# Two-layer relational GNN kernel with residual norms: sampled edge windows, one-hot matmul aggregation, hand-placed semaphores across five engines

A Trainium2 kernel in raw Bass, reviewed for correctness before it was run.

## The reference

~~~python
import numpy as np
import jax
import jax.numpy as jnp
def _softmax(x, axis=-1):
    return jax.nn.softmax(x, axis=axis)
def _gelu(x):
    return jax.nn.gelu(x, approximate=True)
def _silu(x):
    return jax.nn.silu(x)
def _sigmoid(x):
    return jax.nn.sigmoid(x)
def _layernorm(x, axis=-1, eps=1e-05):
    m = jnp.mean(x, axis=axis, keepdims=True)
    v = jnp.var(x, axis=axis, keepdims=True)
    return (x - m) / jnp.sqrt(v + eps)
def _scatter_add(tgt, idx, src, axis=0):
    return tgt.at[idx].add(src)
def _segment_sum(src, seg, n):
    return jax.ops.segment_sum(src, seg, n)
kernel_name = 'mk_gnn_resnorm_d2_gnn_r8_638852'
def setup_inputs(seed: int=0):
    np.random.seed(seed)
    _w = jnp.asarray
    def _rec_inputs():
        import jax
        import jax.numpy as jnp
        _gk = jax.random.key(seed)
        x = -0.000202 + 1 * jax.random.normal(jax.random.fold_in(_gk, 1), (6250, 128), jnp.float32)
        src = jax.random.randint(jax.random.fold_in(_gk, 2), (200000,), 0, 6250, jnp.int32)
        dst = jax.random.randint(jax.random.fold_in(_gk, 3), (200000,), 0, 6250, jnp.int32)
        _o = jnp.argsort(dst, stable=True)
        src = src[_o]
        dst = dst[_o]
        edge_type_200 = jax.random.randint(jax.random.fold_in(_gk, 13), (200000,), 0, 200, jnp.int32)
        return (x, src, dst, edge_type_200)
    x, src, dst, edge_type_200 = _rec_inputs()
    def _L0_gnn_setup():
        import jax, jax.numpy as jnp
        import numpy as np
        N, E, D, R = (6250, 100000, 128, 200)
        key = jax.random.key(seed)
        ks = jax.random.split(key, 8)
        h = jax.random.normal(ks[0], (N, D), jnp.float32)
        emb_rel = jax.random.normal(ks[1], (R, D), jnp.float32)
        loop_weight = jax.random.normal(ks[2], (D, D), jnp.float32) * 0.05
        attn_fc_w = jax.random.normal(ks[3], (D, 3 * D), jnp.float32) * 0.05
        attn_fc2_w = jax.random.normal(ks[4], (1, D), jnp.float32) * 0.05
        src = jax.random.randint(ks[5], (E,), 0, N)
        dst = jax.random.randint(ks[6], (E,), 0, N)
        etype = jax.random.randint(ks[7], (E,), 0, R)
        return {'h': h, 'emb_rel': emb_rel, 'loop_weight': loop_weight, 'attn_fc_w': attn_fc_w, 'attn_fc2_w': attn_fc2_w, 'src': src, 'dst': dst, 'etype': etype}
    _L0_gnn_all = _L0_gnn_setup()
    _L0_gnn_in = {k: v for k, v in _L0_gnn_all.items() if k in ('emb_rel', 'loop_weight', 'attn_fc_w', 'attn_fc2_w')}
    del _L0_gnn_all
    def _L1_gnn_setup():
        import jax, jax.numpy as jnp
        import numpy as np
        N_NODES = 12500
        N_EDGES = 80000
        N_RELS = 200
        D = 128
        RRELU_SLOPE = (1.0 / 8.0 + 1.0 / 3.0) / 2.0
        def rrelu(x):
            return jnp.where(x >= 0, x, x * RRELU_SLOPE)
        def _layer(h, e_h, src, dst, iso_mask, norm, W_r, W_sl, W_el):
            self_msg = jnp.where(iso_mask[:, None], h @ W_el, h @ W_sl)
            msg = (e_h + h[src]) @ W_r
            agg = jax.ops.segment_sum(msg, dst, num_segments=h.shape[0])
            return rrelu(agg * norm + self_msg)
        key = jax.random.key(seed)
        ks = jax.random.split(key, 12)
        inp = {'ent_embed': jax.random.normal(ks[0], (N_NODES, D), dtype=jnp.float32), 'rel_embed': jax.random.normal(ks[1], (N_RELS, D), dtype=jnp.float32), 'norm': jax.random.uniform(ks[2], (N_NODES, 1), dtype=jnp.float32), 'src': jax.random.randint(ks[3], (N_EDGES,), 0, N_NODES), 'dst': jax.random.randint(ks[4], (N_EDGES,), 0, N_NODES), 'rel_id': jax.random.randint(ks[5], (N_EDGES,), 0, N_RELS)}
        scale = 1.0 / np.sqrt(D)
        for i, name in enumerate(['W_r1', 'W_sl1', 'W_el1', 'W_r2', 'W_sl2', 'W_el2']):
            inp[name] = jax.random.uniform(ks[6 + i], (D, D), dtype=jnp.float32, minval=-scale, maxval=scale)
        return inp
    _L1_gnn_all = _L1_gnn_setup()
    _L1_gnn_in = {k: v for k, v in _L1_gnn_all.items() if k in ('rel_embed', 'W_r1', 'W_sl1', 'W_el1', 'W_r2', 'W_sl2', 'W_el2')}
    del _L1_gnn_all
    return {'x': x, 'src': src, 'dst': dst, 'edge_type_200': edge_type_200, 'L0_gnn_emb_rel': _L0_gnn_in['emb_rel'], 'L0_gnn_loop_weight': _L0_gnn_in['loop_weight'], 'L0_gnn_attn_fc_w': _L0_gnn_in['attn_fc_w'], 'L0_gnn_attn_fc2_w': _L0_gnn_in['attn_fc2_w'], 'L1_gnn_rel_embed': _L1_gnn_in['rel_embed'], 'L1_gnn_W_r1': _L1_gnn_in['W_r1'], 'L1_gnn_W_sl1': _L1_gnn_in['W_sl1'], 'L1_gnn_W_el1': _L1_gnn_in['W_el1'], 'L1_gnn_W_r2': _L1_gnn_in['W_r2'], 'L1_gnn_W_sl2': _L1_gnn_in['W_sl2'], 'L1_gnn_W_el2': _L1_gnn_in['W_el2']}
def reference(x, src, dst, edge_type_200, L0_gnn_emb_rel, L0_gnn_loop_weight, L0_gnn_attn_fc_w, L0_gnn_attn_fc2_w, L1_gnn_rel_embed, L1_gnn_W_r1, L1_gnn_W_sl1, L1_gnn_W_el1, L1_gnn_W_r2, L1_gnn_W_sl2, L1_gnn_W_el2):
    import jax
    import jax.numpy as jnp
    def _L0_gnn_ref(h, emb_rel, loop_weight, attn_fc_w, attn_fc2_w, src, dst, etype):
        import jax, jax.numpy as jnp
        import numpy as np
        N, E, D, R = (6250, 100000, 128, 200)
        num_nodes = h.shape[0]
        Ws, Wd, Wr = jnp.split(attn_fc_w, 3, axis=1)
        hs = h[src]
        a = hs @ Ws.T + h[dst] @ Wd.T + emb_rel[etype] @ Wr.T
        e = jax.nn.leaky_relu((a @ attn_fc2_w.T)[:, 0], 0.01)
        m = jax.ops.segment_max(e, dst, num_segments=num_nodes)
        w = jnp.exp(e - m[dst])
        denom = jax.ops.segment_sum(w, dst, num_segments=num_nodes)
        alpha = w / denom[dst]
        agg = jax.ops.segment_sum(alpha[:, None] * hs, dst, num_segments=num_nodes)
        deg = jax.ops.segment_sum(jnp.ones_like(e), dst, num_segments=num_nodes)
        agg = jnp.where(deg[:, None] > 0, agg, h)
        return agg + h @ loop_weight
    def _L1_gnn_ref(ent_embed, rel_embed, norm, src, dst, rel_id, W_r1, W_sl1, W_el1, W_r2, W_sl2, W_el2):
        import jax, jax.numpy as jnp
        import numpy as np
        N_NODES = 12500
        N_EDGES = 80000
        N_RELS = 200
        D = 128
        RRELU_SLOPE = (1.0 / 8.0 + 1.0 / 3.0) / 2.0
        def rrelu(x):
            return jnp.where(x >= 0, x, x * RRELU_SLOPE)
        def _layer(h, e_h, src, dst, iso_mask, norm, W_r, W_sl, W_el):
            self_msg = jnp.where(iso_mask[:, None], h @ W_el, h @ W_sl)
            msg = (e_h + h[src]) @ W_r
            agg = jax.ops.segment_sum(msg, dst, num_segments=h.shape[0])
            return rrelu(agg * norm + self_msg)
        num_nodes = ent_embed.shape[0]
        e_h = rel_embed[rel_id]
        in_deg = jax.ops.segment_sum(jnp.ones_like(dst), dst, num_segments=num_nodes)
        iso_mask = in_deg == 0
        h = ent_embed
        for W_r, W_sl, W_el in [(W_r1, W_sl1, W_el1), (W_r2, W_sl2, W_el2)]:
            h = _layer(h, e_h, src, dst, iso_mask, norm, W_r, W_sl, W_el)
        return h
    deg = jnp.maximum(jax.ops.segment_sum(jnp.ones(dst.shape, jnp.float32), dst, num_segments=6250), 1.0)
    deg_isqrt = deg ** (-0.5)
    x = _layernorm(x + _L0_gnn_ref(x, L0_gnn_emb_rel, L0_gnn_loop_weight, L0_gnn_attn_fc_w, L0_gnn_attn_fc2_w, src, dst, edge_type_200), axis=-1)
    x = _layernorm(x + _L1_gnn_ref(x, L1_gnn_rel_embed, deg_isqrt[:, None], src, dst, edge_type_200, L1_gnn_W_r1, L1_gnn_W_sl1, L1_gnn_W_el1, L1_gnn_W_r2, L1_gnn_W_sl2, L1_gnn_W_el2), axis=-1)
    return x
_drawn_inputs = setup_inputs
def setup_inputs(seed=0):
    import zlib
    import numpy as np
    out = dict(_drawn_inputs(seed))
    spreads = {}
    factors = {}
    for name, (base, spread) in spreads.items():
        noise = np.random.default_rng([zlib.crc32(name.encode()), seed]).standard_normal(out[name].shape)
        drawn = base * np.exp(spread * noise) if base else spread * noise
        out[name] = jnp.asarray(drawn.astype(out[name].dtype))
    for name, factor in factors.items():
        out[name] = (out[name] * factor).astype(out[name].dtype)
    return out
~~~

## The kernel

A first version; none has passed the check yet.

The kernel computes an attention GNN layer, a layer norm, a two-step relational GNN and a second layer norm. It handles 50 tiles of 125 nodes. Sampled prefix counts of the sorted `dst` give each tile a start in the edge list, and windows of 4352 edges are gathered by indirect DMA. Each window is aggregated with one-hot matmuls, and a running maximum keeps the edge softmax stable. All ordering is explicit: one semaphore chain for VectorE dependencies, and seeded counters for double-buffered banks and windows.

~~~python
from contextlib import ExitStack, contextmanager
import concourse.bass as bass
from concourse import mybir
F32 = mybir.dt.float32
BF16 = mybir.dt.bfloat16
I32 = mybir.dt.int32
ALU = mybir.AluOpType
ACT = mybir.ActivationFunctionType
AX = mybir.AxisListType.X
P = 128
N, D, R, E = 6250, 128, 200, 200000
TN = 125
NT = N // TN
PAIRS = NT // 2
C = 34
HC = C // 2
WIN = C * P
SAMP = 32
EP = 125
EW = E // EP
NS = EW // SAMP
NBMAX = -(-E // WIN)
PADW = -(-(NBMAX * WIN + WIN) // P)
PAD = P * PADW
NODST = 16383.0
HW = 132
GRP = 4
NG = -(-C // GRP)
L0_LINKS = 35
SLOPE = (1.0 / 8.0 + 1.0 / 3.0) / 2.0
EPS = 1e-5
assert EP * EW == E and NS * SAMP == EW and NT * TN == N and PAIRS * 2 == NT
class Chain:
    def __init__(self, eng, sem, passed):
        self.passed = passed
        self.eng, self.sem, self.base, self.count = eng, sem, 0, 0
    def link(self, ins):
        ins.then_inc(self.sem, 1)
        self.count += 1
        self.eng.wait_ge(self.sem, self.base + self.count)
    def link_alone(self, ins):
        self.link(ins)
        self.eng.nop().then_inc(self.passed, 1)
    @contextmanager
    def turns(self, turn, each, turns):
        outer = self.base + self.count
        self.base, self.count = outer + turn * each, 0
        yield
        assert self.count == each, (self.count, each)
        self.base, self.count = outer + turns * each, 0
def build(nc, x, src, dst, etype, emb_rel, loop_w, fc_w, fc2_w, rel_emb, W_r, W_sl, W_el, out):
    ctx = ExitStack()
    with ctx:
        def sb(name, shape, dt=F32):
            return ctx.enter_context(nc.sbuf_tensor(name, shape, dt))
        def sem(name):
            return ctx.enter_context(nc.semaphore(name))
        def dram(name, shape, dt):
            return nc.dram_tensor(name, shape, dt, kind="Internal").ap()
        srcp, dstp, etp = (dram(n, (E + PAD,), I32) for n in ("src_padded", "dst_padded", "etype_padded"))
        table = [dram("rows0", (N, HW), F32), dram("rows1", (N, D), F32), dram("rows2", (N, D), F32)]
        xs = sb("xs", [P, NT, HW])
        res = sb("res", [P, NT, D])
        ys = sb("ys", [P, NT, D])
        erel = sb("erel", [P, NT, D])
        ssd = sb("ssd", [P, NT, 2])
        mv = sb("mv", [P, NT, 2])
        rstd = sb("rstd", [P, NT])
        degs = sb("degs", [P, NT])
        norm = sb("norm", [P, NT])
        iso = sb("iso", [P, NT])
        niso = sb("niso", [P, NT])
        rows = sb("rows", [P, 2, C, HW])
        srcw = sb("srcw", [P, 2, C], I32)
        dstw = sb("dstw", [P, 2, C], I32)
        etw = sb("etw", [P, 2, C], I32)
        etf = sb("etf", [P, C])
        dl = sb("dl", [P, C])
        rv = sb("rv", [P, C])
        u = sb("u", [P, C])
        up = sb("up", [P, C])
        z = sb("z", [P, C + 1])
        z2 = sb("z2", [P, C])
        wexp = sb("wexp", [P, C + 1])
        hot = sb("hot", [P, C, P])
        hotb = sb("hotb", [P, C, P], BF16)
        hotT = sb("hotT", [P, C, P], BF16)
        toh = sb("toh", [P, C, R], BF16)
        gmax = sb("gmax", [P, NG])
        bmax = sb("bmax", [P, 1])
        mrun = sb("mrun", [P, 2])
        mold = sb("mold", [P, 4])
        bm = sb("bm", [P, 2])
        bmr = sb("bmr", [P, 2, 2])
        bm3 = sb("bm3", [P, 3, 2], BF16)
        look = sb("look", [P, C, 2])
        acc = sb("acc", [P, 2, HW])
        cacc = sb("cacc", [P, 2, R])
        cT = sb("cT", [P, 2, P])
        fin = sb("fin", [P, 8])
        stat = sb("stat", [P, 6])
        agg = sb("agg", [P, D])
        aggT = sb("aggT", [P, P])
        tmp = sb("tmp", [P, 2, D])
        stage = sb("stage", [P, 2, D])
        nT = sb("nT", [P, 2, P])
        iota_i = sb("iota_i", [P, 256], I32)
        iota = sb("iota", [P, 256])
        iotab = sb("iotab", [P, 256], BF16)
        thr_i = sb("thr_i", [P, NT + 1], I32)
        thr = sb("thr", [P, NT + 1])
        jw_i = sb("jw_i", [P, NBMAX], I32)
        jw = sb("jw", [P, NBMAX])
        later = sb("later", [P, NBMAX])
        ident = sb("ident", [P, P])
        ones = sb("ones", [P, P])
        w2 = sb("w2", [P, 1])
        v3 = sb("v3", [P, 3])
        rrow = sb("rrow", [P, R])
        relr = sb("relr", [P, 2, D])
        wr = sb("wr", [P, 2, D])
        wself = sb("wself", [P, 2, 2 * D])
        epst = sb("epst", [P, 1])
        plan = sb("plan", [P, 64])
        plan2 = sb("plan2", [P, 64])
        plan_i = sb("plan_i", [1, 64], I32)
        part = sb("part", [P, NT + 2])
        lows = sb("lows", [P, 4])
        low = sb("low", [P, 2])
        padz = hot[:, :, :].rearrange("p a b -> p (a b)").bitcast(I32)
        early = hotb[:, :, :].rearrange("p a b -> p (a b)").bitcast(F32)
        wfc, vrb, embT, wloop = early[:, 0:384], early[:, 384:512], early[:, 512:712], early[:, 712:842]
        embr = early[:, 842:1098].rearrange("p (a f) -> p a f", a=2)
        scr = rows[:, :, :, :].rearrange("p s a b -> p (s a b)")
        dall = scr[:, 5696:5696 + 2 * EW].bitcast(I32)
        bank = [ctx.enter_context(nc.psum_tensor(f"bank{i}", [P, 512], F32)) for i in range(8)]
        S = {}
        def s(name):
            if name not in S:
                S[name] = sem(name)
            return S[name]
        for name in ("xs_zero ld_w loads_x ld_dst ld_next out_stored pads edges iotas consts plan nb_ready v3_ready vrb_ready vsd emb_t emb_c rrow_ps "
                     "part_ready cnt_ps lowT low_ps low_in low_c dve_seq dve_passed pool_passed pool_c "
                     "x_ready xt_ready mx_done mt_done bm_ready lk_ready d_ready w_ready oh_ready mask_ready wm_ready "
                     "acc_ready c_ready cc_ready ct_ready ctc_ready er_ready er_done st_out").split():
            s(name)
        win = [sem(f"win{p}") for p in range(2)]
        win_free = [sem(f"win_free{p}") for p in range(2)]
        gath = [[sem(f"gath{p}{j}") for j in range(2)] for p in range(2)]
        lay = [{n: sem(f"{n}_{k}") for n in ("hot_ready", "acc_ready", "s_ready", "sT_ready", "sTc_ready", "o_ready")}
               | {"win": [sem(f"win_{k}{p}") for p in range(2)],
                  "win_free": [sem(f"win_free_{k}{p}") for p in range(2)],
                  "gath": [[sem(f"gath_{k}{p}{j}") for j in range(2)] for p in range(2)]} for k in range(2)]
        ph = [{n: sem(f"{n}_ph{k}") for n in ("nsrc", "staged", "tp", "xt", "mp", "nd", "var", "rs", "stored")} for k in range(3)]
        block = ctx.enter_context(nc.Block())
        def windows(eng, nb):
            @contextmanager
            def loop():
                with eng.Fori(0, PAIRS) as i:
                    with eng.Fori(0, nb) as b:
                        yield i, b, i * nb + b
            return loop()
        def at(t, q, i):
            return t[:, bass.ds(2 * i + q, 1), :].rearrange("p a f -> p (a f)")
        def window_list(a, start):
            return a[bass.ds(start, WIN)].rearrange("(p c) -> p c", c=C)
        @block.sync
        def _(sp):
            sp.dma_start(dall[0:EP, 0:EW], dst.rearrange("(p e) -> p e", p=EP)).then_inc(s("ld_dst"), 16)
            sp.wait_ge(s("xs_zero"), 1)
            sp.dma_start(xs[0:TN, :, 0:D], x.rearrange("(t p) f -> p t f", p=TN)).then_inc(s("loads_x"), 16)
            for a, b in ((src, srcp), (dst, dstp), (etype, etp)):
                sp.dma_start(b[0:E].rearrange("(p e) -> p e", p=EP), a.rearrange("(p e) -> p e", p=EP)).then_inc(s("edges"), 16)
            sp.wait_ge(s("pads"), 1)
            sp.dma_start(srcp[E:E + PAD].rearrange("(p e) -> p e", p=P), padz[:, 0:PADW]).then_inc(s("edges"), 16)
            sp.dma_start(etp[E:E + PAD].rearrange("(p e) -> p e", p=P), padz[:, 0:PADW]).then_inc(s("edges"), 16)
            sp.wait_ge(s("pads"), 2)
            sp.dma_start(dstp[E:E + PAD].rearrange("(p e) -> p e", p=P), padz[:, PADW:2 * PADW]).then_inc(s("edges"), 16)
            sp.wait_ge(s("edges"), 96)
            sp.dma_start(dall[0:EP, EW:2 * EW], dstp[1:E + 1].rearrange("(p e) -> p e", p=EP)).then_inc(s("ld_next"), 16)
            sp.wait_ge(ph[0]["nd"], NT + 2)
            sp.dma_start(table[0].rearrange("(t p) f -> p t f", p=TN), xs[0:TN, :, :]).then_inc(ph[0]["stored"], 16)
            sp.wait_ge(s("nb_ready"), 1)
            nb = sp.value_load(plan_i[0:1, NT:NT + 1], min_val=1, max_val=NBMAX)
            def load_windows(win, free):
                with windows(sp, nb) as (i, b, n):
                    for p in range(2):
                        first = sp.value_load(plan_i[0:1, bass.ds(2 * i + p, 1)], min_val=0, max_val=E)
                        sp.wait_ge(free[p], n + 1)
                        for a, w in ((srcp, srcw), (dstp, dstw), (etp, etw)):
                            sp.dma_start(w[:, p, :], window_list(a, first + b * WIN)).then_inc(win[p], 16)
            load_windows(win, win_free)
            for k in range(2):
                sp.wait_ge(ph[k + 1]["nsrc"], NT)
                sp.dma_start(table[k + 1].rearrange("(t p) f -> p t f", p=TN),
                             (xs[0:TN, :, 0:D] if k == 0 else ys[0:TN, :, :])).then_inc(ph[k + 1]["stored"], 16)
                load_windows(lay[k]["win"], lay[k]["win_free"])
            sp.wait_ge(s("st_out"), 1)
            sp.dma_start(out.rearrange("(t p) f -> p t f", p=TN), ys[0:TN, :, :]).then_inc(s("out_stored"), 16)
            sp.wait_ge(s("out_stored"), 16)
        @block.gpsimd
        def _(pool):
            pool.memset(padz[:, 0:PADW], 0).then_inc(s("pads"), 1)
            pool.memset(padz[:, PADW:2 * PADW], int(NODST)).then_inc(s("pads"), 1)
            pool.iota(iota_i[:], [[1, 256]], base=0, channel_multiplier=0).then_inc(s("iotas"), 1)
            pool.iota(thr_i[:], [[TN, NT + 1]], base=0, channel_multiplier=0).then_inc(s("iotas"), 1)
            pool.iota(jw_i[:], [[WIN, NBMAX]], base=0, channel_multiplier=0).then_inc(s("iotas"), 1)
            pool.memset(ident[:], 0.0).then_inc(s("pool_c"), 1)
            pool.wait_ge(s("pool_c"), 1)
            pool.affine_select(out=ident[:], in_=ident[:], compare_op=ALU.not_equal, fill=1.0, base=0,
                               pattern=[[-1, P]], channel_multiplier=1).then_inc(s("consts"), 1)
            for p in range(2):
                pool.nop().then_inc(win_free[p], 1)
                for k in range(2):
                    pool.nop().then_inc(lay[k]["win_free"][p], 1)
            for k in range(3):
                pool.nop().then_inc(ph[k]["tp"], 2)
            def stage_rows(k, source):
                with pool.Fori(0, PAIRS) as i:
                    for q in range(2):
                        if k > 0:
                            pool.wait_ge(ph[k]["nsrc"], 2 * i + q + 1)
                        pool.wait_ge(ph[k]["tp"], 2 * i + q + 1)
                        pool.tensor_copy(stage[:, q, :], source[:, bass.ds(2 * i + q, 1), 0:D].rearrange("p a f -> p (a f)"))\
                            .then_inc(ph[k]["staged"], 1)
            pool.wait_ge(s("loads_x"), 16)
            stage_rows(0, xs)
            pool.wait_ge(s("nb_ready"), 1)
            nb = pool.value_load(plan_i[0:1, NT:NT + 1], min_val=1, max_val=NBMAX)
            def gather(tab, width, stored, win, gath, n0):
                pool.wait_ge(stored, 16)
                with windows(pool, nb) as (i, b, n):
                    for p in range(2):
                        pool.wait_ge(win[p], (n + 1) * 48)
                        pool.nop().then_inc(s("pool_passed"), 1)
                        for c in range(C):
                            pool.indirect_dma_start(
                                out=rows[:, p, c, 0:width], out_offset=None, in_=tab,
                                in_offset=bass.IndirectOffsetOnAxis(ap=srcw[:, p, c:c + 1], axis=0)
                            ).then_inc(gath[p][c // HC], 16)
            gather(table[0], HW, ph[0]["stored"], win, gath, 0)
            for k in range(2):
                stage_rows(k + 1, xs if k == 0 else ys)
                gather(table[k + 1], D, ph[k + 1]["stored"], lay[k]["win"], lay[k]["gath"], k + 1)
        @block.scalar
        def _(act):
            for d_, s_ in ((wfc[:], fc_w), (embr[0:P, 0, :], emb_rel[0:P]), (embr[0:R - P, 1, :], emb_rel[P:R]),
                           (relr[0:P, 0, :], rel_emb[0:P]), (relr[0:R - P, 1, :], rel_emb[P:R]),
                           (wloop[:, 0:D], loop_w), (wr[:, 0, :], W_r[0]), (wr[:, 1, :], W_r[1]),
                           (wself[:, 0, 0:D], W_el[0]), (wself[:, 0, D:2 * D], W_sl[0]),
                           (wself[:, 1, 0:D], W_el[1]), (wself[:, 1, D:2 * D], W_sl[1]),
                           (w2[:], fc2_w.rearrange("a k -> k a"))):
                act.dma_start(d_, s_).then_inc(s("ld_w"), 16)
            act.dma_start(plan2[0:1, 60:61], fc2_w[0:1, 0:1]).then_inc(s("ld_w"), 16)
            act.wait_ge(s("nb_ready"), 1)
            nb = act.value_load(plan_i[0:1, NT:NT + 1], min_val=1, max_val=NBMAX)
            def node_phase(k):
                with act.Fori(0, PAIRS) as i:
                    for q in range(2):
                        act.wait_ge(ph[k]["tp"], 2 * i + q + 3)
                        act.activation(nT[:, q, :], bank[q][:, 0:P], ACT.Copy).then_inc(ph[k]["xt"], 1)
            node_phase(0)
            with windows(act, nb) as (i, b, n):
                for p in range(2):
                    t = 2 * n + p
                    for g in range(NG):
                        w = min(GRP, C - g * GRP)
                        act.wait_ge(s("mx_done"), t * NG + g + 3)
                        act.activation(hotT[:, g * GRP:g * GRP + w, :],
                                       bank[g % 2][:, 0:w * P].rearrange("p (c e) -> p c e", e=P),
                                       ACT.Sign).then_inc(s("mt_done"), 1)
                    act.wait_ge(s("d_ready"), t + 1)
                    act.activation(wexp[:], z[:], ACT.Exp).then_inc(s("w_ready"), 1)
                    act.wait_ge(s("ct_ready"), t + 1)
                    act.activation(cT[:, 0, :], bank[5][:, 0:P], ACT.Copy).then_inc(s("ctc_ready"), 1)
                    act.activation(cT[0:R - P, 1, :], bank[5][0:R - P, P:2 * P], ACT.Copy).then_inc(s("ctc_ready"), 1)
                    act.wait_ge(s("er_ready"), t + 1)
                    act.activation(at(erel, p, i), bank[6][:, 0:D], ACT.Copy).then_inc(s("er_done"), 1)
            for k in range(2):
                if k == 0:
                    act.wait_ge(ph[1]["var"], 2)
                    act.activation(rstd[:], mv[:, :, 1], ACT.Sqrt, bias=epst[:, 0:1]).then_inc(ph[1]["rs"], 1)
                    act.activation(norm[:], degs[:], ACT.Sqrt).then_inc(ph[1]["rs"], 1)
                node_phase(k + 1)
                L = lay[k]
                with windows(act, nb) as (i, b, n):
                    for p in range(2):
                        act.wait_ge(L["sT_ready"], 2 * n + p + 1)
                        act.activation(aggT[:], bank[5][:, 0:P], ACT.Copy).then_inc(L["sTc_ready"], 1)
            act.wait_ge(ph[0]["var"], 1)
            act.activation(rstd[:], mv[:, :, 1], ACT.Sqrt, bias=epst[:, 0:1]).then_inc(ph[0]["rs"], 1)
        @block.tensor
        def _(pe):
            pe.wait_ge(s("consts"), 2)
            pe.wait_ge(s("part_ready"), 1)
            pe.matmul(bank[7][0:1, 0:NT + 2], ones[0:EP, 0:1], part[0:EP, :], start=True, stop=True).then_inc(s("cnt_ps"), 1)
            pe.wait_ge(s("ld_w"), 16 * 14)
            for j in range(3):
                m = pe.matmul(bank[4][:, j:j + 1], wfc[:, j * D:(j + 1) * D], w2[:, 0:1], start=True, stop=True)
            m.then_inc(s("v3_ready"), 1)
            pe.transpose(bank[5][:, 0:P], embr[:, 0, :], ident[:])
            pe.transpose(bank[5][:, P:R], embr[0:R - P, 1, :], ident[0:R - P, 0:R - P]).then_inc(s("emb_t"), 1)
            pe.wait_ge(s("vrb_ready"), 1)
            pe.matmul(bank[6][:, 0:R], vrb[:], embT[:], start=True, stop=True).then_inc(s("rrow_ps"), 1)
            def node_phase(k, rhs, width):
                with pe.Fori(0, PAIRS) as i:
                    for q in range(2):
                        pe.wait_ge(ph[k]["staged"], 2 * i + q + 1)
                        pe.transpose(bank[q][:, 0:P], stage[:, q, :], ident[:]).then_inc(ph[k]["tp"], 1)
                    for q in range(2):
                        pe.wait_ge(ph[k]["xt"], 2 * i + q + 1)
                        pe.wait_ge(ph[k]["nd"], 2 * i + q + 1)
                        pe.matmul(bank[2 + q][:, 0:width], nT[:, q, :], rhs, start=True, stop=True).then_inc(ph[k]["mp"], 1)
            pe.wait_ge(s("vsd"), 1)
            pe.wait_ge(s("loads_x"), 16)
            node_phase(0, wloop[:], D + 2)
            pe.wait_ge(s("lowT"), 1)
            pe.transpose(bank[4][0:1, 0:P], lows[:, 0:1], ident[:]).then_inc(s("low_ps"), 1)
            pe.wait_ge(s("low_in"), 1)
            pe.matmul(bank[4][:, 256:257], ones[0:1, :], lows[0:1, 2:3], start=True, stop=True).then_inc(s("low_ps"), 1)
            pe.wait_ge(s("nb_ready"), 1)
            nb = pe.value_load(plan_i[0:1, NT:NT + 1], min_val=1, max_val=NBMAX)
            with windows(pe, nb) as (i, b, n):
                for p in range(2):
                    t = 2 * n + p
                    for g in range(NG):
                        w = min(GRP, C - g * GRP)
                        pe.wait_ge(s("x_ready"), t * NG + g + 1)
                        pe.wait_ge(s("mx_done"), t * NG + g + 1)
                        pe.wait_ge(s("mt_done"), t * NG + g + 1)
                        for c in range(g * GRP, g * GRP + w):
                            m = pe.transpose(bank[g % 2][:, (c % GRP) * P:(c % GRP + 1) * P], hot[:, c, :], ident[:])
                        m.then_inc(s("xt_ready"), 1)
                    pe.wait_ge(s("bm_ready"), t + 1)
                    pe.wait_ge(s("mt_done"), t * NG + NG + 2)
                    for c in range(C):
                        m = pe.matmul(bank[2][:, 6 * c:6 * c + 6], hotT[:, c, :], bm3[:, :, :], start=True, stop=True)
                    m.then_inc(s("lk_ready"), 1)
                    for c in range(C):
                        if c % HC == 0:
                            pe.wait_ge(s("oh_ready"), 2 * t + c // HC + 1)
                        pe.wait_ge(s("mask_ready"), t * C + c + 1)
                        m = pe.matmul(bank[4][:, 0:R], hotb[:, c, :], toh[:, c, :], start=(c == 0), stop=(c == C - 1))
                    m.then_inc(s("c_ready"), 1)
                    for c in range(C):
                        pe.wait_ge(s("wm_ready"), t * C + c + 1)
                        m = pe.matmul(bank[3][:, 0:D + 2], hot[:, c, :], rows[:, p, c, 0:D + 2], start=(c == 0), stop=(c == C - 1))
                    m.then_inc(s("acc_ready"), 1)
                    pe.wait_ge(s("cc_ready"), t + 1)
                    pe.transpose(bank[5][:, 0:P], cacc[:, p, 0:P], ident[:])
                    pe.transpose(bank[5][0:R - P, P:2 * P], cacc[:, p, P:R], ident[:]).then_inc(s("ct_ready"), 1)
                    pe.wait_ge(s("ctc_ready"), 2 * t + 2)
                    pe.matmul(bank[6][:, 0:D], cT[:, 0, :], relr[:, 0, :], start=True, stop=False)
                    pe.matmul(bank[6][:, 0:D], cT[0:R - P, 1, :], relr[0:R - P, 1, :], start=False, stop=True).then_inc(s("er_ready"), 1)
            for k in range(2):
                node_phase(k + 1, wself[:, k, :], 2 * D)
                L = lay[k]
                with windows(pe, nb) as (i, b, n):
                    for p in range(2):
                        t = 2 * n + p
                        for c in range(C):
                            if c % HC == 0:
                                pe.wait_ge(L["gath"][p][c // HC], (n + 1) * (16 * HC))
                            pe.wait_ge(L["hot_ready"], t * C + c + 1)
                            m = pe.matmul(bank[3 + p][:, 0:D], hot[:, c, :], rows[:, p, c, 0:D], start=(c == 0), stop=(c == C - 1))
                        m.then_inc(L["acc_ready"], 1)
                        pe.wait_ge(L["s_ready"], t + 1)
                        pe.transpose(bank[5][:, 0:P], agg[:], ident[:]).then_inc(L["sT_ready"], 1)
                        pe.wait_ge(L["sTc_ready"], t + 1)
                        pe.matmul(bank[6][:, 0:D], aggT[:], wr[:, k, :], start=True, stop=True).then_inc(L["o_ready"], 1)
        @block.vector
        def _(v):
            ch = Chain(v, s("dve_seq"), s("dve_passed"))
            link, link_alone = ch.link, ch.link_alone
            v.memset(xs[96:P, :, :], 0.0).then_inc(s("xs_zero"), 1)
            v.memset(ones[:], 1.0).then_inc(s("consts"), 1)
            v.memset(epst[:], EPS)
            v.memset(later[:], 1.0)
            v.memset(acc[:], 0.0)
            v.memset(cacc[:], 0.0)
            v.memset(mrun[:], 0.0)
            v.memset(lows[:], 0.0)
            v.memset(cT[:], 0.0)
            link(v.memset(part[:], 0.0))
            v.memset(later[:, 0:1], 0.0)
            v.wait_ge(s("iotas"), 3)
            v.tensor_copy(iota[:], iota_i[:])
            v.tensor_copy(iotab[:], iota_i[:])
            v.tensor_copy(jw[:], jw_i[:])
            link(v.tensor_copy(thr[:], thr_i[:]))
            v.wait_ge(s("ld_dst"), 16)
            smp = scr[0:EP, 0:NS]
            cmp = scr[0:EP, 64:64 + (NT + 1) * NS].rearrange("p (t m) -> p t m", m=NS)
            link(v.tensor_copy(smp, dall[0:EP, 0:EW:SAMP]))
            link(v.tensor_tensor(cmp, scr[0:EP, 0:NS][:, None, :].broadcast_to([EP, NT + 1, NS]),
                                 thr[0:EP, :][:, :, None].broadcast_to([EP, NT + 1, NS]), ALU.is_lt))
            link(v.tensor_reduce(part[0:EP, 0:NT + 1], cmp, AX, ALU.add))
            v.wait_ge(s("ld_next"), 16)
            viol = scr[0:EP, 4096:4096 + EW]
            link(v.tensor_tensor(viol, dall[0:EP, 0:EW], dall[0:EP, EW:2 * EW], ALU.is_gt))
            v.tensor_reduce(part[0:EP, NT + 1:NT + 2], viol, AX, ALU.add).then_inc(s("part_ready"), 1)
            v.wait_ge(s("cnt_ps"), 1)
            cnt, base, need = plan[0:1, 0:NT + 2], plan2[0:1, 0:NT], plan[0:1, 0:NT]
            link(v.tensor_copy(plan[0:1, 0:NT + 2], bank[7][0:1, 0:NT + 2]))
            link(v.tensor_scalar(plan2[0:1, 56:57], plan[0:1, NT + 1:NT + 2], 0.0, None, ALU.is_equal))
            link(v.tensor_scalar(base, plan[0:1, 0:NT], float(SAMP), -float(SAMP), ALU.mult, ALU.add))
            link(v.tensor_scalar(base, base, 0.0, plan2[0:1, 56:57], ALU.max, ALU.mult))
            v.tensor_scalar(plan2[0:1, 57:58], plan2[0:1, 56:57], -2.0 * E, 2.0 * E, ALU.mult, ALU.add)
            link(v.scalar_tensor_tensor(part[0:1, 0:NT], plan[0:1, 1:NT + 1], float(SAMP), base, ALU.mult, ALU.subtract))
            link(v.tensor_reduce(plan2[0:1, 58:59], part[0:1, 0:NT], AX, ALU.max))
            link(v.tensor_tensor(plan2[0:1, 59:60], plan2[0:1, 58:59], plan2[0:1, 57:58], ALU.max))
            link(v.tensor_scalar(part[0:1, 0:NBMAX], jw[0:1, :], plan2[0:1, 59:60], None, ALU.is_lt))
            link(v.tensor_reduce(plan2[0:1, NT:NT + 1], part[0:1, 0:NBMAX], AX, ALU.add))
            v.tensor_copy(plan_i[0:1, 0:NT + 1], plan2[0:1, 0:NT + 1]).then_inc(s("nb_ready"), 1)
            v.wait_ge(s("nb_ready"), 1)
            nb = v.value_load(plan_i[0:1, NT:NT + 1], min_val=1, max_val=NBMAX)
            v.wait_ge(s("v3_ready"), 1)
            link(v.tensor_copy(v3[:], bank[4][:, 0:3]))
            v.wait_ge(s("emb_t"), 1)
            v.tensor_copy(wloop[:, D:D + 2], v3[:, 0:2]).then_inc(s("vsd"), 1)
            link(v.tensor_copy(embT[:], bank[5][:, 0:R]))
            v.tensor_scalar(vrb[:], ones[:], v3[:, 2:3], None, ALU.mult).then_inc(s("vrb_ready"), 1)
            v.wait_ge(s("rrow_ps"), 1)
            link(v.tensor_copy(rrow[:], bank[6][:, 0:R]))
            v.wait_ge(s("loads_x"), 16)
            v.memset(ssd[:], 0.0)
            v.memset(xs[:, :, D + 1:D + 2], 1.0)
            link(v.memset(xs[:, :, D + 2:HW], 0.0))
            for k in range(3):
                v.nop().then_inc(ph[k]["nd"], 2)
            v.nop().then_inc(s("mx_done"), 2)
            v.nop().then_inc(s("mt_done"), 2)
            with v.Fori(0, PAIRS) as i:
                for q in range(2):
                    v.wait_ge(ph[0]["mp"], 2 * i + q + 1)
                    v.tensor_tensor(at(res, q, i), xs[:, bass.ds(2 * i + q, 1), 0:D].rearrange("p a f -> p (a f)"),
                                    bank[2 + q][:, 0:D], ALU.add)
                    v.tensor_copy(at(ssd, q, i), bank[2 + q][:, D:D + 2])
                    v.tensor_copy(xs[:, bass.ds(2 * i + q, 1), D:D + 1].rearrange("p a f -> p (a f)"),
                                  bank[2 + q][:, D:D + 1]).then_inc(ph[0]["nd"], 1)
            v.wait_ge(ph[0]["nd"], NT + 2)
            v.tensor_reduce(lows[:, 0:1], ssd[:, :, 0], AX, ALU.min).then_inc(s("lowT"), 1)
            v.tensor_reduce(lows[0:1, 3:4], rrow[0:1, :], AX, ALU.min)
            v.wait_ge(s("low_ps"), 1)
            link(v.tensor_reduce(lows[0:1, 1:2], bank[4][0:1, 0:P], AX, ALU.min))
            v.tensor_tensor(lows[0:1, 2:3], lows[0:1, 1:2], lows[0:1, 3:4], ALU.add).then_inc(s("low_in"), 1)
            v.wait_ge(s("low_ps"), 2)
            link(v.tensor_copy(low[:, 0:1], bank[4][:, 256:257]))
            link(v.tensor_scalar(low[:, 1:2], low[:, 0:1], -1.0, None, ALU.add))
            LINKS = 2 * L0_LINKS
            with windows(v, nb) as (i, b, n), ch.turns(n, LINKS, nb * PAIRS):
                for p in range(2):
                    t = 2 * n + p
                    v.wait_ge(win[p], (n + 1) * 48)
                    v.tensor_copy(etf[:], etw[:, p, :])
                    link(v.tensor_scalar(dl[:], dstw[:, p, :], thr[:, bass.ds(2 * i + p, 1)], None, ALU.subtract))
                    for c in range(C):
                        r = v.scalar_tensor_tensor(toh[:, c, :], iota[:, 0:R], etf[:, c:c + 1], rrow[:],
                                                   ALU.is_equal, ALU.mult, accum_out=rv[:, c:c + 1])
                    link(r)
                    for j in range(2):
                        v.wait_ge(gath[p][j], (n + 1) * (16 * HC))
                        cs = slice(j * HC, (j + 1) * HC)
                        link(v.tensor_tensor(u[:, cs], rows[:, p, cs, D], rv[:, cs], ALU.add))
                        link(v.tensor_scalar(up[:, cs], u[:, cs], low[:, 0:1], 1.0, ALU.subtract, ALU.add))
                    def reduce_group(g):
                        w = min(GRP, C - g * GRP)
                        v.wait_ge(s("xt_ready"), t * NG + g + 1)
                        return v.tensor_reduce(gmax[:, g:g + 1], bank[g % 2][:, 0:w * P], AX, ALU.max).then_inc(s("mx_done"), 1)
                    for g in range(NG):
                        for c in range(g * GRP, min(C, g * GRP + GRP)):
                            r = v.tensor_scalar(hot[:, c, :], iota[:, 0:P], dl[:, c:c + 1], up[:, c:c + 1],
                                                ALU.is_equal, ALU.mult)
                        r.then_inc(s("x_ready"), 1)
                        if g >= 1:
                            reduce_group(g - 1)
                    reduce_group(NG - 1)
                    v.wait_ge(s("mx_done"), t * NG + NG + 2)
                    bt = ssd[:, bass.ds(2 * i + p, 1), 1:2].rearrange("p a f -> p (a f)")
                    first = later[:, bass.ds(b, 1)]
                    def max_of(o, top):
                        link(v.scalar_tensor_tensor(mold[:, 2:3], top, low[:, 1:2], bt, ALU.add, ALU.add))
                        link(v.scalar_tensor_tensor(o, mold[:, 2:3], 0.01, mold[:, 2:3], ALU.mult, ALU.max))
                    link(v.tensor_reduce(bmax[:], gmax[:], AX, ALU.max))
                    max_of(mold[:, 0:1], mrun[:, p:p + 1])
                    link(v.scalar_tensor_tensor(mrun[:, p:p + 1], mrun[:, p:p + 1], first, bmax[:], ALU.mult, ALU.max))
                    max_of(bm[:, 1:2], mrun[:, p:p + 1])
                    v.nop().then_inc(s("dve_passed"), 1)
                    link(v.tensor_copy(bm[:, 0:1], bt))
                    link(v.tensor_copy(bm3[:, 0, :], bm[:]))
                    link(v.tensor_tensor(bmr[:, 0, :], bm[:], bm3[:, 0, :], ALU.subtract))
                    link(v.tensor_copy(bm3[:, 1, :], bmr[:, 0, :]))
                    link(v.tensor_tensor(bmr[:, 1, :], bmr[:, 0, :], bm3[:, 1, :], ALU.subtract))
                    v.tensor_copy(bm3[:, 2, :], bmr[:, 1, :]).then_inc(s("bm_ready"), 1)
                    v.tensor_tensor(z[:, C:C + 1], mold[:, 0:1], bm[:, 1:2], ALU.subtract)
                    for j in range(2):
                        cs = slice(j * HC, (j + 1) * HC)
                        v.tensor_tensor(toh[:, cs, :], iotab[:, 0:R][:, None, :].broadcast_to([P, HC, R]),
                                        etf[:, cs][:, :, None].broadcast_to([P, HC, R]), ALU.is_equal).then_inc(s("oh_ready"), 1)
                        for c in range(j * HC, (j + 1) * HC):
                            v.tensor_scalar(hotb[:, c, :], iotab[:, 0:P], dl[:, c:c + 1], None, ALU.is_equal).then_inc(s("mask_ready"), 1)
                    v.wait_ge(s("lk_ready"), t + 1)
                    look3 = bank[2][:, 0:6 * C].rearrange("p (c j k) -> p c j k", j=3, k=2)
                    link(v.tensor_copy(look[:], look3[:, :, 0, :]))
                    link(v.tensor_tensor(look[:], look[:], look3[:, :, 1, :], ALU.add))
                    link(v.tensor_tensor(look[:], look[:], look3[:, :, 2, :], ALU.add))
                    link(v.tensor_tensor(z[:, 0:C], u[:], look[:, :, 0], ALU.add))
                    link(v.scalar_tensor_tensor(z2[:], z[:, 0:C], 0.01, z[:, 0:C], ALU.mult, ALU.max))
                    link(v.tensor_tensor(z[:, 0:C], z2[:], look[:, :, 1], ALU.subtract))
                    v.tensor_scalar(z[:], z[:], 1.0, None, ALU.min).then_inc(s("d_ready"), 1)
                    v.wait_ge(s("w_ready"), t + 1)
                    for c in range(C):
                        v.tensor_scalar(hot[:, c, :], iota[:, 0:P], dl[:, c:c + 1], wexp[:, c:c + 1],
                                        ALU.is_equal, ALU.mult).then_inc(s("wm_ready"), 1)
                    v.wait_ge(s("c_ready"), t + 1)
                    v.scalar_tensor_tensor(cacc[:, p, :], cacc[:, p, :], first, bank[4][:, 0:R], ALU.mult, ALU.add).then_inc(s("cc_ready"), 1)
                    v.wait_ge(s("acc_ready"), t + 1)
                    v.nop().then_inc(win_free[p], 1)
                    link(v.tensor_tensor(fin[:, 0:1], wexp[:, C:C + 1], first, ALU.mult))
                    link(v.scalar_tensor_tensor(acc[:, p, 0:D + 2], acc[:, p, 0:D + 2], fin[:, 0:1], bank[3][:, 0:D + 2], ALU.mult, ALU.add))
                    deg, has, no, den, rec = (fin[:, j:j + 1] for j in range(1, 6))
                    link(v.tensor_reduce(deg, cacc[:, p, :], AX, ALU.add))
                    v.tensor_scalar(has, deg, 0.0, None, ALU.is_gt)
                    link(v.tensor_scalar(no, deg, 0.0, None, ALU.is_equal))
                    one = lambda a: a[:, bass.ds(2 * i + p, 1)]
                    v.tensor_scalar(one(degs), deg, 1.0, None, ALU.max)
                    v.tensor_copy(one(niso), has)
                    v.tensor_copy(one(iso), no)
                    link(v.tensor_tensor(den, acc[:, p, D + 1:D + 2], no, ALU.add))
                    link(v.reciprocal(rec, den))
                    link(v.tensor_tensor(rec, rec, has, ALU.mult))
                    link(v.scalar_tensor_tensor(agg[:], acc[:, p, 0:D], rec, at(res, p, i), ALU.mult, ALU.add))
                    link_alone(v.scalar_tensor_tensor(agg[:], xs[:, bass.ds(2 * i + p, 1), 0:D].rearrange("p a f -> p (a f)"), no, agg[:],
                                                ALU.mult, ALU.add))
                    v.tensor_copy(at(ys, p, i), agg[:])
                    link_alone(v.bn_stats(stat[:], agg[:]))
                    link_alone(v.bn_aggr(fin[:, 6:8], stat[:]))
                    link_alone(v.tensor_copy(at(mv, p, i), fin[:, 6:8]))
            v.nop().then_inc(ph[1]["var"], 2)
            def layer_norm(k, to):
                v.wait_ge(ph[k]["rs"], 2 if k == 1 else 1)
                if k == 1:
                    v.reciprocal(norm[:], norm[:])
                link_alone(v.reciprocal(rstd[:], rstd[:]))
                with v.Fori(0, PAIRS) as i:
                    for q in range(2):
                        tl = bass.ds(2 * i + q, 1)
                        v.tensor_scalar(to[:, tl, 0:D].rearrange("p a f -> p (a f)"), at(ys, q, i),
                                        mv[:, tl, 0:1].rearrange("p a f -> p (a f)"), rstd[:, tl],
                                        ALU.subtract, ALU.mult).then_inc(ph[k]["nsrc"], 1)
            layer_norm(1, xs)
            for k in range(2):
                with v.Fori(0, PAIRS) as i, ch.turns(i, 2, PAIRS):
                    for q in range(2):
                        tl = bass.ds(2 * i + q, 1)
                        v.wait_ge(ph[k + 1]["mp"], 2 * i + q + 1)
                        link(v.tensor_scalar(tmp[:, q, :], bank[2 + q][:, D:2 * D], niso[:, tl], None, ALU.mult))
                        v.scalar_tensor_tensor(at(res, q, i), bank[2 + q][:, 0:D], iso[:, tl], tmp[:, q, :],
                                               ALU.mult, ALU.add).then_inc(ph[k + 1]["nd"], 1)
                v.wait_ge(ph[k + 1]["nd"], NT + 2)
                L = lay[k]
                with windows(v, nb) as (i, b, n), ch.turns(n, 2 * (6 + 3 * k), nb * PAIRS):
                    for p in range(2):
                        t = 2 * n + p
                        tl = bass.ds(2 * i + p, 1)
                        v.wait_ge(L["win"][p], (n + 1) * 48)
                        link(v.tensor_scalar(dl[:], dstw[:, p, :], thr[:, tl], None, ALU.subtract))
                        for c in range(C):
                            v.tensor_scalar(hot[:, c, :], iota[:, 0:P], dl[:, c:c + 1], None, ALU.is_equal).then_inc(L["hot_ready"], 1)
                        v.wait_ge(L["acc_ready"], t + 1)
                        link(v.scalar_tensor_tensor(acc[:, p, 0:D], acc[:, p, 0:D], later[:, bass.ds(b, 1)], bank[3 + p][:, 0:D],
                                                    ALU.mult, ALU.add))
                        v.nop().then_inc(L["win_free"][p], 1)
                        link(v.tensor_tensor(agg[:], acc[:, p, 0:D], at(erel, p, i), ALU.add))
                        v.nop().then_inc(L["s_ready"], 1)
                        v.wait_ge(L["o_ready"], t + 1)
                        link(v.scalar_tensor_tensor(tmp[:, 0, :], bank[6][:, 0:D], norm[:, tl], at(res, p, i), ALU.mult, ALU.add))
                        link_alone(v.scalar_tensor_tensor(tmp[:, 1, :], tmp[:, 0, :], SLOPE, tmp[:, 0, :], ALU.mult, ALU.max))
                        if k == 0:
                            link_alone(v.tensor_copy(at(ys, p, i), tmp[:, 1, :]))
                        else:
                            link_alone(v.tensor_tensor(agg[:], xs[:, tl, 0:D].rearrange("p a f -> p (a f)"), tmp[:, 1, :], ALU.add))
                            v.tensor_copy(at(ys, p, i), agg[:])
                            link_alone(v.bn_stats(stat[:], agg[:]))
                            link_alone(v.bn_aggr(fin[:, 6:8], stat[:]))
                            link_alone(v.tensor_copy(at(mv, p, i), fin[:, 6:8]))
                if k == 0:
                    v.nop().then_inc(ph[2]["nsrc"], NT)
            v.nop().then_inc(ph[0]["var"], 1)
            layer_norm(0, ys)
            v.wait_ge(ph[0]["nsrc"], NT)
            v.nop().then_inc(s("st_out"), 1)
_INS = ['x', 'src', 'dst', 'edge_type_200', 'L0_gnn_emb_rel', 'L0_gnn_loop_weight', 'L0_gnn_attn_fc_w', 'L0_gnn_attn_fc2_w',
        'L1_gnn_rel_embed', 'L1_gnn_W_r1', 'L1_gnn_W_sl1', 'L1_gnn_W_el1', 'L1_gnn_W_r2', 'L1_gnn_W_sl2', 'L1_gnn_W_el2']
def kernel(**inputs):
    import numpy as _np
    import concourse.bacc as _bacc
    from concourse import mybir as _mybir
    from concourse.bass_utils import run_bass_kernel_spmd as _run
    nc = _bacc.Bacc("TRN2", target_bir_lowering=False, num_devices=1)
    arrays, a = {}, {}
    for name in _INS:
        v = _np.ascontiguousarray(inputs[name])
        arrays[f"in_{name}_dram"] = v
        a[name] = nc.dram_tensor(f"in_{name}_dram", v.shape, _mybir.dt.from_np(v.dtype), kind="ExternalInput").ap()
    out = nc.dram_tensor("out_0_dram", (N, D), F32, kind="ExternalOutput").ap()
    build(nc, a['x'], a['src'], a['dst'], a['edge_type_200'], a['L0_gnn_emb_rel'], a['L0_gnn_loop_weight'],
          a['L0_gnn_attn_fc_w'], a['L0_gnn_attn_fc2_w'], a['L1_gnn_rel_embed'],
          [a['L1_gnn_W_r1'], a['L1_gnn_W_r2']], [a['L1_gnn_W_sl1'], a['L1_gnn_W_sl2']],
          [a['L1_gnn_W_el1'], a['L1_gnn_W_el2']], out)
    r = _run(nc, [arrays], core_ids=[0])
    return r.results[0]["out_0_dram"]
~~~

## The check

The check is the build for the chip, then a run in the instruction-level simulator with its race detector on. The run must end, and the outputs must be finite and agree with the reference within bounds. The ways it can end:

A. it passes
B. a data race: two accesses to the same memory (SBUF, PSUM or DRAM) that nothing orders, a PSUM bank conflict among them
C. a semaphore race: a wait that different increments can meet, or an increment or clear that is not ordered with a wait and can change what the wait sees
D. deadlock or hang: instructions wait on each other for ever, whether the build finds the cycle, the simulator stops, or the run times out
E. NaN or inf turns up in an output or on the way
F. wrong values: finite, but they differ from the reference by more than the check allows
G. a read of memory that was never written or still holds another tile's data, or an access out of bounds
H. the build refuses the kernel: no space, an operand or instruction that the hardware rules do not allow, or a check of the builder such as low-precision accumulation
I. the chip stops the program with an error

## The review, before the run

**Window plan.** Samples sit at multiples of 32, so `base = 32*cnt-32` lies at or before a tile's first edge and `32*cnt[t+1]` at or after its last. A tile has about 4000 edges (sigma 63) plus at most 64 of slack, so `nb` should be 1. The furthest read is E+46·4352, and PAD is 204544. Pad edges have dst 16383 and match no column. Safe.

**Chain counts.** One L0 pass per `p` has 6 links to the end of `up`, 11 through `bmr[:, 1]`, 6 for look and z, and 12 to `mv`. That makes 35, equal to `L0_LINKS`. The later layers have 6 and 9, matching `6 + 3 * k`. The node loop has 2 per trip. Unlinked VectorE writes have a later link, or a wait on another semaphore that VectorE raises, before their first VectorE reader.

**Transpose banks 0/1.** PE waits `mx_done` and `mt_done` at `t*NG+g+1`. With the seed of 2, this means group index-2 is finished. NG is 9, so parity breaks between windows: (t,8) and (t+1,0) both use bank 0. That gap is closed by `pe.wait_ge(s("mt_done"), t * NG + NG + 2)` before the lookups, since ACT reads each group only after its reduce. No two engines meet in a bank.

**Bank 6.** Nothing waits on `er_done`. PE rewrites bank 6 only after `ctc_ready` of the next window, or `sTc_ready` in a layer. ACT issues both after the erel copy, so in-order ACT covers it.

**Banks 2–5.** Bank 2 is read into `look` under links before the next `bm_ready`. Bank 4 is guarded by `c_ready` and the next masks, bank 3 by the linked `acc`, and bank 5 by `ctc_ready` or `sTc_ready`.

**Seeded counters.** `tp` and `win_free` are raised by Pool nops and later by PE or VectorE. `mt_done` is raised by a VectorE nop and then by ACT. In each case the second engine increments only after something that depends on the seed, so no wait is ambiguous. `tp` ends at 52, ACT's last threshold. `nd` also ends at 52.

**Nop increments.** The PSUM page of the Trainium skill warns that a nop does not signal completion of earlier engine work. `win_free`, `s_ready`, `var` and the `ph[2]` `nsrc` follow links or completed waits on the protected data.

**Gathers.** Each `gath` semaphore receives 17·16 = 272 per window, and consumers wait for the full total. The next group cannot start before `win_free`, which follows `acc_ready`. PE has then finished reading `rows`.

**Aliases.** `padz` in `hot`, `early` in `hotb` and `dall` in `rows` are dead before reuse, via `ld_next`, the PE node phase and `nb_ready`. `hotT`, `toh`, `bm3` and `cT` have their readers waited for.

**Uninitialised data.** `xs[96:P]` is zeroed before the load. Columns 128 to 131 are filled before the table store. `acc`, `cacc`, `mrun` and `part` are cleared. Partitions 125–127 carry finite values that are never stored.

**Space.** SBUF totals about 210.7 KB with 32-byte padding. The SBUF page of the Trainium skill leaves about 208 KiB, or 212992 bytes. It fits, narrowly.

**Numerics.** Rounding is monotone, so `up` stays at least 1 and `Sign` gives a clean mask. Leaky ReLU is monotone, so the maximum may be taken before it. The three-part bf16 split keeps the looked-up maximum near fp32. `z` is clamped at 1 before Exp. `den` gets `no` added for an empty node. Residuals and norms match the reference.

**Least trust.** Builder acceptance is the weak point: the 3-D `bm3[:, :, :]` against a 6-column output, `accum_out` on `scalar_tensor_tensor` (it must sum), and waits on expressions such as `i * nb + b`. The second doubt is whether the detector resolves the strided `xs` memset against Pool's concurrent reads of columns 0:128. The bytes are disjoint.

Chances: A 0.59, B 0.08, C 0.05, D 0.06, E 0.02, F 0.06, G 0.02, H 0.11, I 0.01.

Forecast: A

## The result

The version passed the check.

## Why

The run shows that the build accepted the kernel, that the race detector stayed quiet, and that the outputs matched. No run with a part left out is shown, so the account below rests on reading the lines.

**Transpose banks across windows.** `NG` is 9, so group 8 of one window and group 0 of the next both use bank 0. Take t = 0. At group 0 of the next window, PE waits for `mx_done` and `mt_done` to reach 10. With the seed of 2, that proves only groups 0 to 7 are finished. Group 8 is covered by the earlier `pe.wait_ge(s("mt_done"), t * NG + NG + 2)`, which is 11, the seed plus nine. ACT reads each group only after its reduce, so VectorE is covered too. One less in that threshold would let PE read the last `hotT` group before it is written (not run). The overwrite of bank 0 would still be held back: PE waits for `ctc_ready` before the next window, and ACT issues those copies after group 8's `Sign`.

**Increments on nops.** The Trainium skill's PSUM page says a nop's increment does not prove that earlier engine work has completed. In the layer loops, `v.nop().then_inc(L["s_ready"], 1)` follows `link(v.tensor_tensor(agg[:], ...`. That link waits on the add's own semaphore. With the link replaced by the bare add and the link count adjusted to match, PE could transpose an unfinished `agg` (not run).

**VectorE chain.** One trip makes 70 links in the first layer, and 12 or 18 in the later ones. `assert self.count == each, (self.count, each)` checks this at build. A wrong constant would stop the build rather than shift later thresholds.

**`erel`.** ACT writes it, and VectorE reads it in both later layers. Nothing waits on `er_done`. The order comes from ACT's queue: the copies precede `ACT.Sqrt` on `rstd`, whose increment VectorE awaits in `v.wait_ge(ph[k]["rs"], 2 if k == 1 else 1)`. A second path gives the same order: the `node_phase(1)` copies also follow in ACT's queue, PE waits for their `xt`, and VectorE waits for PE's `mp` before it reads `erel`.

**Gathers.** Seventeen indirect DMAs share each `gath` semaphore, giving 272 per window. Consumers wait for the full `(n + 1) * (16 * HC)`. The next gathers into the same half need `win`, whose loads need `win_free`. A wait on part of the total would prove nothing about which rows had landed.

**Finite values.** A column whose edge belongs to another tile and matches none of the 128 mask columns looks up 0, so `z` is not bounded by its own maximum. `v.tensor_scalar(z[:], z[:], 1.0, None, ALU.min)` keeps Exp finite before it meets a zero mask. The same clamp covers `wexp[:, C:C+1]`, which at b = 0 comes from another tile's old maximum (or the initial zero) and is multiplied by `first` = 0. The `+1` in `up` keeps every masked entry positive, so `ACT.Sign` returns a clean one-hot.

**Space.** Adding up the buffers with 32-byte padding gives 210656 bytes per partition, against about 208 KiB.

**What is not settled.** A tile has about 4000 edges with a spread near 63 and at most 64 of slack, so `nb` is very probably 1. The pass then says little about `later` = 1, the rescaling by the old maximum, or window offsets with b > 0. The branch for unsorted `dst` was also idle, because the inputs are sorted. One pass does not show which orderings had slack.

## On a chip

A simulator pass leaves open whether PSUM accesses really stay apart under chip timing: the Trainium skill's PSUM page says the hardware does not arbitrate a bank and quadrant shared by two engines, and raises an error. The ScalarE page calls the real `Exp` and `Sqrt` tables far from fp32-exact. No chip run is shown.

## The review in hindsight

The forecast was right. One sound step was working the seeded counters out with numbers: the review saw that "parity breaks between windows" and closed the gap with the `mt_done` wait before the lookups. Treating the nop increments it listed as suspect, and looking for the link or wait before them, was another.

There are two real gaps. The review noted that "Nothing waits on `er_done`", but closed this only for bank 6. VectorE's later read of `erel` has no direct wait either. Its order runs through ACT's queue and then the `rs` semaphore, or `xt` and `mp`, and the review did not state that.

It also found that `nb` should be 1, but did not add that a pass would then leave the multi-window arithmetic almost untested.

The doubts it ranked highest were builder acceptance of `bm3[:, :, :]`, of `accum_out`, and of waits on loop expressions. The pass closed them. The code alone could not.

## What to carry to other kernels

Where a seeded counter guards alternating banks and the groups per trip are odd, work out the trip boundary with numbers, since a "two groups back" wait no longer names the same bank. For each semaphore increment on a nop that signals finished engine work, find the completed wait or explicit drain before it that covers the data. For a semaphore that nothing waits on, trace every reader of what its instruction wrote, not only the bank it read. Ask which loop counts the test inputs really reach before taking a pass as proof of every path.
